# Rescheduled projection phase: order and PSUM banks of the V, third Q/K chunk and output projections, with the x split and Q/K evacuation moved to match

A Trainium2 kernel in raw Bass, reviewed for correctness before it was run.

## The reference

~~~python
import numpy as np
import jax
import jax.numpy as jnp
def _softmax(x, axis=-1):
    return jax.nn.softmax(x, axis=axis)
def _gelu(x):
    return jax.nn.gelu(x, approximate=True)
def _silu(x):
    return jax.nn.silu(x)
def _sigmoid(x):
    return jax.nn.sigmoid(x)
def _layernorm(x, axis=-1, eps=1e-05):
    m = jnp.mean(x, axis=axis, keepdims=True)
    v = jnp.var(x, axis=axis, keepdims=True)
    return (x - m) / jnp.sqrt(v + eps)
def _scatter_add(tgt, idx, src, axis=0):
    return tgt.at[idx].add(src)
def _segment_sum(src, seg, n):
    return jax.ops.segment_sum(src, seg, n)
kernel_name = 'mk_adj_resnorm_d1_adj_r2_b85545'
def setup_inputs(seed: int=0):
    np.random.seed(seed)
    _w = jnp.asarray
    def _rec_inputs():
        import jax
        import jax.numpy as jnp
        _gk = jax.random.key(seed)
        x = -0.0001538 + 1 * jax.random.normal(jax.random.fold_in(_gk, 1), (64, 128, 384), jnp.float32)
        _w = (1.0 + jnp.arange(128, dtype=jnp.float32)) ** (-0.5)
        _w = _w / _w.mean()
        _pij = jnp.clip(0.015625 * _w[:, None] * _w[None, :], 0.0, 1.0)
        _a = jax.random.uniform(jax.random.fold_in(_gk, 2), (64, 128, 128)) < _pij
        _a = jnp.logical_or(_a, jnp.swapaxes(_a, -1, -2))
        _a = jnp.logical_or(_a, jnp.eye(128, dtype=bool))
        _af = _a.astype(jnp.float32)
        _af = _af * jax.random.uniform(jax.random.fold_in(_gk, 3), (64, 128, 128), jnp.float32, 0.05, 4.42607)
        adj = _af
        return (x, adj)
    x, adj = _rec_inputs()
    def _L0_gnn_setup():
        import jax, jax.numpy as jnp
        import numpy as np
        NUM_HEADS = 12
        HIDDEN = 384
        HEAD = HIDDEN // NUM_HEADS
        SCALE = HIDDEN ** (-0.5)
        key = jax.random.key(seed)
        ks = jax.random.split(key, 8)
        B, N = (16, 256)
        std = HIDDEN ** (-0.5)
        return {'x': jax.random.normal(ks[0], (B, N, HIDDEN), dtype=jnp.float32), 'encoding_bias': jax.random.normal(ks[1], (B, N, N), dtype=jnp.float32), 'Wq': jax.random.normal(ks[2], (HIDDEN, HIDDEN), dtype=jnp.float32) * std, 'Wk': jax.random.normal(ks[3], (HIDDEN, HIDDEN), dtype=jnp.float32) * std, 'Wv': jax.random.normal(ks[4], (HIDDEN, HIDDEN), dtype=jnp.float32) * std, 'bv': jax.random.normal(ks[5], (HIDDEN,), dtype=jnp.float32) * 0.01, 'Wo': jax.random.normal(ks[6], (HIDDEN, HIDDEN), dtype=jnp.float32) * std, 'bo': jax.random.normal(ks[7], (HIDDEN,), dtype=jnp.float32) * 0.01}
    _L0_gnn_all = _L0_gnn_setup()
    _L0_gnn_in = {k: v for k, v in _L0_gnn_all.items() if k in ('Wq', 'Wk', 'Wv', 'bv', 'Wo', 'bo')}
    del _L0_gnn_all
    return {'x': x, 'adj': adj, 'L0_gnn_Wq': _L0_gnn_in['Wq'], 'L0_gnn_Wk': _L0_gnn_in['Wk'], 'L0_gnn_Wv': _L0_gnn_in['Wv'], 'L0_gnn_bv': _L0_gnn_in['bv'], 'L0_gnn_Wo': _L0_gnn_in['Wo'], 'L0_gnn_bo': _L0_gnn_in['bo']}
def reference(x, adj, L0_gnn_Wq, L0_gnn_Wk, L0_gnn_Wv, L0_gnn_bv, L0_gnn_Wo, L0_gnn_bo):
    import jax
    import jax.numpy as jnp
    def _L0_gnn_ref(x, encoding_bias, Wq, Wk, Wv, bv, Wo, bo):
        import jax, jax.numpy as jnp
        import numpy as np
        NUM_HEADS = 12
        HIDDEN = 384
        HEAD = HIDDEN // NUM_HEADS
        SCALE = HIDDEN ** (-0.5)
        B, N, _ = x.shape
        q = (x @ Wq.T).reshape(B, N, NUM_HEADS, HEAD)
        k = (x @ Wk.T).reshape(B, N, NUM_HEADS, HEAD)
        v = (x @ Wv.T + bv).reshape(B, N, NUM_HEADS, HEAD)
        a = jnp.einsum('bnhd,bmhd->bhnm', q, k) * SCALE + encoding_bias[:, None, :, :]
        pad_mask = jnp.all(a == 0, axis=-1)
        a = jnp.where(pad_mask[..., None], -jnp.inf, a)
        a = jax.nn.softmax(a, axis=-1)
        a = jnp.nan_to_num(a)
        o = jnp.einsum('bhnm,bmhd->bnhd', a, v).reshape(B, N, HIDDEN)
        return o @ Wo.T + bo
    x = _layernorm(x + _L0_gnn_ref(x, adj, L0_gnn_Wq, L0_gnn_Wk, L0_gnn_Wv, L0_gnn_bv, L0_gnn_Wo, L0_gnn_bo), axis=-1)
    return x
_drawn_inputs = setup_inputs
def setup_inputs(seed=0):
    import zlib
    import numpy as np
    out = dict(_drawn_inputs(seed))
    spreads = {}
    factors = {'L0_gnn_bv': 5.251, 'L0_gnn_bo': 5.795}
    for name, (base, spread) in spreads.items():
        noise = np.random.default_rng([zlib.crc32(name.encode()), seed]).standard_normal(out[name].shape)
        drawn = base * np.exp(spread * noise) if base else spread * noise
        out[name] = jnp.asarray(drawn.astype(out[name].dtype))
    for name, factor in factors.items():
        out[name] = (out[name] * factor).astype(out[name].dtype)
    return out
~~~

## The kernel before

This version passed the check below.

~~~python
from contextlib import ExitStack
import concourse.bass as bass
from concourse import mybir
F32 = mybir.dt.float32
F32R = mybir.dt.float32r
ALU = mybir.AluOpType
ACT = mybir.ActivationFunctionType
AX_X = mybir.AxisListType.X
HEADS = 12
EPS = 1e-5
FLOAT_MAX = 3.4028234e38
GB = 4
def graph_attention(nc, x, xT, adj, wqT, wkT, wvT, woT, bv, bo, out):
    GRAPHS, N, HID = x.shape
    P = 128
    HD = HID // HEADS
    HC = P // HD
    PAIRS = HC // 2
    NC = HID // P
    GROUPS = GRAPHS // GB
    UNITS = NC * GB
    SCALE = float(HID) ** -0.5
    V_BANK = (1, 1, 0, 1)
    K_MOVES, Q_MOVES = 2 * HC, HC
    A_RING, E_RING, PS_RING = 3, 6, 2
    T_LAG, PV_LAG, O_LAG = 3, 4, 5
    assert N == P and HC * N == 512 and GB * N == 512
    ctx = ExitStack()
    with ctx:
        def sb(name, shape, dt=F32):
            return ctx.enter_context(nc.sbuf_tensor(name, shape, dt))
        def psum(name, shape):
            return ctx.enter_context(nc.psum_tensor(name, shape, F32))
        def sem(name):
            return ctx.enter_context(nc.semaphore(name))
        w_raw = sb("w_raw", [P, 2, NC, HID])
        w_hi = {w: sb(f"w{w}_hi", [P, NC, HID], F32R) for w in "qkvo"}
        w_lo = {w: sb(f"w{w}_lo", [P, NC, HID], F32R) for w in "qkvo"}
        bv_rows = sb("bv_rows", [P, HID])
        bo_rows = sb("bo_rows", [P, HID])
        ident = sb("ident", [P, P])
        zeros = sb("zeros", [P, P])
        neg_half = sb("neg_half", [P, GB])
        xT_raw = sb("xT_raw", [P, NC, GB * N])
        xT_hi = sb("xT_hi", [P, NC, GB * N], F32R)
        xT_lo = sb("xT_lo", [P, NC, GB * N], F32R)
        adj_raw = sb("adj_raw", [P, GB, N])
        neg_adj = sb("neg_adj", [P, GB, N])
        q_parts = sb("q_parts", [P, 2, 2, GB * N], F32R)
        k_parts = sb("k_parts", [P, 2, 2, GB * N], F32R)
        q_stack = sb("q_stack", [P, NC, 2, PAIRS, GB * N], F32R)
        k_stack = [sb(f"k_stack{c}", [P, PAIRS, GB, 2, N], F32R) for c in range(NC)]
        v = sb("v", [P, GB, HID])
        neg_logits = sb("neg_logits", [P, A_RING, HC, N])
        probs = sb("probs", [P, E_RING, HC, N])
        probs_T = sb("probs_T", [P, PS_RING, HC, N])
        neg_max = sb("neg_max", [P, E_RING, HC])
        abs_max = sb("abs_max", [P, E_RING, HC])
        exp_sum = sb("exp_sum", [P, E_RING, HC])
        inv_sum = sb("inv_sum", [P, E_RING, HC])
        row_scale = sb("row_scale", [P, E_RING, HC])
        oT_hi = sb("oT_hi", [P, NC, GB * N], F32R)
        oT_lo = sb("oT_lo", [P, NC, GB * N], F32R)
        x_rows = sb("x_rows", [P, GB, HID])
        y = sb("y", [P, GB, HID])
        stats = sb("stats", [P, GB, 6])
        mean_var = sb("mean_var", [P, GB, 2])
        var_eps = sb("var_eps", [P, GB])
        inv_std = sb("inv_std", [P, GB])
        ps_scores = [psum(f"ps_scores{i}", [P, HC * N]) for i in range(2)]
        ps_probsT = [psum(f"ps_probsT{i}", [P, HC * N]) for i in range(2)]
        ps_oT = [psum(f"ps_oT{i}", [P, HC * N]) for i in range(2)]
        ps_proj = [psum(f"ps_proj{i}", [P, 512]) for i in range(2)]
        w_loaded = [sem(f"w_loaded_{w}") for w in "kqvo"]
        rows_loaded = sem("rows_loaded")
        w_split_hi = sem("w_split_hi")
        w_split_lo = sem("w_split_lo")
        wq_scaled = sem("wq_scaled")
        consts_ready = sem("consts_ready")
        ident_zeroed = sem("ident_zeroed")
        stacks_zeroed = sem("stacks_zeroed")
        xT_loaded = sem("xT_loaded")
        x_loaded = sem("x_loaded")
        adj_loaded = sem("adj_loaded")
        k_moved = [sem(f"k_moved{c}") for c in range(NC)]
        q_moved = [sem(f"q_moved{c}") for c in range(NC)]
        stored = sem("stored")
        xT_hi_done = sem("xT_hi_done")
        xT_lo_done = sem("xT_lo_done")
        neg_adj_done = sem("neg_adj_done")
        bo_added = sem("bo_added")
        qk_product = sem("qk_product")
        qk_hi_done = sem("qk_hi_done")
        qk_lo_done = sem("qk_lo_done")
        v_product = sem("v_product")
        v_done = sem("v_done")
        scores_done = sem("scores_done")
        logits_done = sem("logits_done")
        abs_done = sem("abs_done")
        exp_done = sem("exp_done")
        inv_done = sem("inv_done")
        row_scale_done = sem("row_scale_done")
        probs_scaled = sem("probs_scaled")
        transposed = sem("transposed")
        probs_T_done = sem("probs_T_done")
        values_done = sem("values_done")
        oT_hi_done = sem("oT_hi_done")
        oT_lo_done = sem("oT_lo_done")
        out_product = sem("out_product")
        y_done = sem("y_done")
        stats_done = sem("stats_done")
        mean_done = sem("mean_done")
        var_eps_done = sem("var_eps_done")
        inv_std_done = sem("inv_std_done")
        normed = sem("normed")
        def at(g, a_group, i):
            return g * a_group + (i + 1)
        def unit(g, u, prev, cur):
            if u >= UNITS:
                return None
            if u < 0:
                return (g - 1, u + UNITS) if prev else None
            return (g, u) if cur else None
        def bodies(engine, body):
            body(-1, prev=False, cur=False, nxt=True)
            body(0, prev=False, cur=True, nxt=True)
            with engine.Fori(1, GROUPS - 1) as g:
                body(g, prev=True, cur=True, nxt=True)
            body(GROUPS - 1, prev=True, cur=True, nxt=False)
            body(GROUPS, prev=True, cur=False, nxt=False)
        def two_units(t, u):
            b = u % GB - 1
            return t[:, b * N:(b + 2) * N]
        block = ctx.enter_context(nc.Block())
        @block.sync
        def _(sp):
            def load_xT(g):
                sp.dma_start(xT_raw[:], xT[bass.ds(g, 1)].rearrange("o p c n -> (o p) c n")).then_inc(xT_loaded, 16)
            def load_adj(g):
                sp.dma_start(adj_raw[:], adj[bass.ds(g * GB, GB)].rearrange("b n m -> n b m")).then_inc(adj_loaded, 16)
            def load_x(g):
                sp.dma_start(x_rows[:], x[bass.ds(g * GB, GB)].rearrange("b n d -> n b d")).then_inc(x_loaded, 16)
            def move_k(g, c):
                sp.wait_ge(qk_lo_done, at(g, 2 * NC, 2 * c))
                for h in range(HC):
                    pair, j = divmod(h, 2)
                    for r in range(2):
                        row = r * P // 2 + j * HD
                        src = k_parts[h * HD:(h + 1) * HD, c % 2, r].rearrange("p (b m) -> p b m", b=GB)
                        sp.dma_start(k_stack[c][row:row + HD, pair, :, j].bitcast(F32),
                                     src.bitcast(F32)).then_inc(k_moved[c], 16)
            def move_q(g, c):
                sp.wait_ge(qk_lo_done, at(g, 2 * NC, 2 * c + 1))
                half = P // 2
                for pair in range(PAIRS):
                    for r in range(2):
                        sp.dma_start(q_stack[r * half:(r + 1) * half, c, :, pair].bitcast(F32),
                                     q_parts[pair * half:(pair + 1) * half, c % 2].bitcast(F32)).then_inc(q_moved[c], 16)
            w_dram = {"k": wkT, "q": wqT, "v": wvT, "o": woT}
            for i, w in enumerate("kq"):
                sp.dma_start(w_raw[:, i], w_dram[w].rearrange("(c p) n -> p c n", p=P)).then_inc(w_loaded[i], 16)
                if i == 0:
                    load_xT(0)
            load_adj(0)
            sp.dma_start(bv_rows[:], bv.partition_broadcast(P)).then_inc(rows_loaded, 16)
            sp.dma_start(bo_rows[:], bo.partition_broadcast(P)).then_inc(rows_loaded, 16)
            for i, w in ((2, "v"), (3, "o")):
                sp.wait_ge(w_split_lo, i - 1)
                sp.dma_start(w_raw[:, i % 2], w_dram[w].rearrange("(c p) n -> p c n", p=P)).then_inc(w_loaded[i], 16)
            sp.wait_ge(stacks_zeroed, NC)
            def store(g, b):
                sp.wait_ge(normed, at(g, GB, b))
                sp.dma_start(out[bass.ds(g * GB + b, 1)].rearrange("o n d -> (o n) d"), y[:, b]).then_inc(stored, 16)
            def body(g, prev, cur, nxt):
                if nxt and cur:
                    sp.wait_ge(xT_hi_done, at(g, NC, NC - 1))
                    sp.wait_ge(xT_lo_done, at(g, NC, NC - 1))
                    load_xT(g + 1)
                    sp.wait_ge(neg_adj_done, at(g, GB, GB - 1))
                    load_adj(g + 1)
                if cur:
                    move_k(g, 2)
                    move_q(g, 2)
                    if prev:
                        sp.wait_ge(y_done, at(g - 1, GB, GB - 1))
                    load_x(g)
                if nxt:
                    move_k(g + 1, 0)
                    move_q(g + 1, 0)
                if prev:
                    store(g - 1, 0)
                if nxt:
                    move_k(g + 1, 1)
                if prev:
                    store(g - 1, 1)
                    store(g - 1, 2)
                if nxt:
                    move_q(g + 1, 1)
                if prev:
                    store(g - 1, 3)
            bodies(sp, body)
            sp.wait_ge(stored, 16 * GRAPHS)
        @block.gpsimd
        def _(pool):
            nc.gpsimd.memset(ident[:], 0.0).then_inc(ident_zeroed, 1)
            nc.gpsimd.memset(zeros[:], 0.0).then_inc(consts_ready, 1)
            nc.gpsimd.memset(neg_half[:], -0.5).then_inc(consts_ready, 1)
            pool.wait_ge(ident_zeroed, 1)
            nc.gpsimd.affine_select(out=ident[:], in_=ident[:], compare_op=ALU.not_equal, fill=1.0, base=0,
                                    pattern=[[-1, P]], channel_multiplier=1).then_inc(consts_ready, 1)
            for c in range(NC):
                nc.gpsimd.memset(k_stack[c][:].rearrange("p i b j m -> p (i b j m)").bitcast(F32), 0.0) \
                    .then_inc(stacks_zeroed, 1)
            pool.wait_ge(consts_ready, 3)
            pool.wait_ge(adj_loaded, 16)
            for b in range(GB):
                nc.gpsimd.tensor_tensor(neg_adj[:, b], zeros[:], adj_raw[:, b], ALU.subtract).then_inc(neg_adj_done, 1)
            pool.wait_ge(rows_loaded, 32)
            def body(g, prev, cur, nxt):
                for s in range(UNITS):
                    if nxt and 4 <= s < 4 + NC:
                        kc = s - 4
                        pool.wait_ge(xT_hi_done, at(g + 1, NC, kc))
                        nc.gpsimd.tensor_tensor(xT_lo[:, kc], xT_raw[:, kc], xT_hi[:, kc].bitcast(F32),
                                                ALU.subtract).then_inc(xT_lo_done, 1)
                    if prev and s < GB:
                        if s == 0:
                            pool.wait_ge(x_loaded, g * 16)
                        nc.gpsimd.tensor_tensor(x_rows[:, s], x_rows[:, s], bo_rows[:], ALU.add).then_inc(bo_added, 1)
                    if nxt and cur and s >= UNITS - GB:
                        b = s - (UNITS - GB)
                        if b == 0:
                            pool.wait_ge(adj_loaded, (g + 2) * 16)
                        pool.wait_ge(logits_done, at(g, UNITS, s))
                        nc.gpsimd.tensor_tensor(neg_adj[:, b], zeros[:], adj_raw[:, b], ALU.subtract) \
                            .then_inc(neg_adj_done, 1)
                    if prev and s == 8:
                        pool.wait_ge(var_eps_done, at(g - 1, 1, 0))
                        nc.gpsimd.tensor_tensor(inv_std[:], var_eps[:], neg_half[:], ALU.pow).then_inc(inv_std_done, 1)
                    if cur:
                        pool.wait_ge(row_scale_done, at(g, UNITS, s))
                        e = probs[:, s % E_RING]
                        nc.gpsimd.tensor_tensor(e, e, row_scale[:, s % E_RING].unsqueeze(2).to_broadcast([P, HC, N]),
                                                ALU.mult).then_inc(probs_scaled, 1)
            bodies(pool, body)
        @block.scalar
        def _(act):
            def exp_unit(g, u):
                act.wait_ge(logits_done, at(g, UNITS, u))
                r = u % E_RING
                for h in range(HC):
                    last = nc.scalar.activation(probs[:, r, h], neg_logits[:, u % A_RING, h], ACT.Exp, scale=-1.0,
                                                bias=neg_max[:, r, h:h + 1], accum_out=exp_sum[:, r, h:h + 1])
                last.then_inc(exp_done, 1)
            def qk_hi(g, c, is_q, bank):
                act.wait_ge(qk_product, at(g, 2 * NC, 2 * c + is_q))
                moved, moves, parts = (q_moved, Q_MOVES, q_parts) if is_q else (k_moved, K_MOVES, k_parts)
                if c == 2:
                    act.wait_ge(moved[0], (g + 1) * 16 * moves)
                elif not (isinstance(g, int) and g == 0):
                    act.wait_ge(moved[2 if c == 0 else 1], g * 16 * moves)
                nc.scalar.copy(parts[:, c % 2, 0], ps_proj[bank][:]).then_inc(qk_hi_done, 1)
            def body(g, prev, cur, nxt):
                for s in range(UNITS):
                    if (s - O_LAG) % 2 == 1 and (w := unit(g, s - O_LAG, prev, cur)):
                        gw, u = w
                        c = u // GB
                        act.wait_ge(values_done, at(gw, UNITS, u))
                        if c == 0 and not (gw is g and not prev):
                            act.wait_ge(out_product, at(gw - 1, GB, u % GB))
                        nc.scalar.copy(two_units(oT_hi[:, c], u), two_units(ps_oT[(u // 2) % 2], 2 * ((u // 2) % 2) + 1)) \
                            .then_inc(oT_hi_done, 1)
                    if w := unit(g, s - T_LAG, prev, cur):
                        gw, u = w
                        act.wait_ge(transposed, at(gw, UNITS, u))
                        if u >= PS_RING or not (gw is g and not prev):
                            act.wait_ge(values_done, at(gw, UNITS, u - PS_RING))
                        nc.scalar.copy(probs_T[:, u % PS_RING].rearrange("p h n -> p (h n)"),
                                       ps_probsT[u % 2][:]).then_inc(probs_T_done, 1)
                    if nxt and s >= 8:
                        qk_hi(g + 1, (s - 8) // 2, s % 2, s % 2)
                    if cur:
                        if s >= E_RING or prev:
                            act.wait_ge(transposed, at(g, UNITS, s - E_RING))
                        exp_unit(g, s)
                    if cur and s in (0, 1):
                        qk_hi(g, 2, s, 0)
            bodies(act, body)
        @block.vector
        def _(dve):
            for i, w in enumerate("kqvo"):
                raw = w_raw[:, i % 2]
                dve.wait_ge(w_loaded[i], 16)
                if w == "q":
                    nc.vector.tensor_scalar(raw, raw, -SCALE, None, ALU.mult).then_inc(wq_scaled, 1)
                    dve.wait_ge(wq_scaled, 1)
                nc.vector.tensor_copy(w_hi[w][:], raw).then_inc(w_split_hi, 1)
                dve.wait_ge(w_split_hi, i + 1)
                nc.vector.tensor_tensor(w_lo[w][:], raw, w_hi[w][:].bitcast(F32), ALU.subtract).then_inc(w_split_lo, 1)
                if i == 1:
                    dve.wait_ge(xT_loaded, 16)
                    for kc in range(NC):
                        nc.vector.tensor_copy(xT_hi[:, kc], xT_raw[:, kc]).then_inc(xT_hi_done, 1)
            def logits_waits(g, u):
                dve.wait_ge(scores_done, at(g, UNITS, u))
                if u < GB:
                    dve.wait_ge(neg_adj_done, at(g, GB, u))
            def minus_logits(u):
                b = u % GB
                for h in range(HC):
                    last = nc.vector.tensor_tensor_reduce(
                        out=neg_logits[:, u % A_RING, h], in0=ps_scores[u % 2][:, h * N:(h + 1) * N],
                        in1=neg_adj[:, b], scale=1.0, scalar=FLOAT_MAX, op0=ALU.add, op1=ALU.min,
                        accum_out=neg_max[:, u % E_RING, h:h + 1])
                last.then_inc(logits_done, 1)
            def qk_lo(g, c, is_q, bank):
                dve.wait_ge(qk_hi_done, at(g, 2 * NC, 2 * c + is_q))
                parts = q_parts if is_q else k_parts
                hi, lo = parts[:, c % 2, 0], parts[:, c % 2, 1]
                nc.vector.tensor_tensor(lo, ps_proj[bank][:], hi.bitcast(F32), ALU.subtract).then_inc(qk_lo_done, 1)
            def residual(g, b, later):
                dve.wait_ge(out_product, at(g, GB, b))
                dve.wait_ge(bo_added, at(g, GB, b))
                if b == 0 and later:
                    dve.wait_ge(stored, g * GB * 16)
                nc.vector.tensor_tensor(y[:, b], ps_proj[b % 2][:, 0:HID], x_rows[:, b], ALU.add).then_inc(y_done, 1)
                dve.wait_ge(y_done, at(g, GB, b))
                nc.vector.bn_stats(stats[:, b], y[:, b]).then_inc(stats_done, 1)
                dve.wait_ge(w_split_lo, 4)
                dve.wait_ge(stats_done, at(g, GB, b))
                nc.vector.bn_aggr(mean_var[:, b], stats[:, b]).then_inc(mean_done, 1)
            def body(g, prev, cur, nxt):
                for s in range(UNITS):
                    if (s - O_LAG) % 2 == 1 and (w := unit(g, s - O_LAG, prev, cur)):
                        gw, u = w
                        c = u // GB
                        dve.wait_ge(oT_hi_done, at(gw, UNITS // 2, u // 2))
                        nc.vector.tensor_tensor(two_units(oT_lo[:, c], u),
                                                two_units(ps_oT[(u // 2) % 2], 2 * ((u // 2) % 2) + 1),
                                                two_units(oT_hi[:, c], u).bitcast(F32), ALU.subtract).then_inc(oT_lo_done, 1)
                    if cur:
                        logits_waits(g, s)
                    w = unit(g, s - 1, prev, cur)
                    if w:
                        gw, u = w
                        r = u % E_RING
                        dve.wait_ge(exp_done, at(gw, UNITS, u))
                        nc.vector.reciprocal(inv_sum[:, r], exp_sum[:, r]).then_inc(inv_done, 1)
                    if cur:
                        minus_logits(s)
                    if w:
                        dve.wait_ge(inv_done, at(gw, UNITS, u))
                        dve.wait_ge(abs_done, at(gw, UNITS, u))
                        nc.vector.scalar_tensor_tensor(out=row_scale[:, r], in0=abs_max[:, r], scalar=0.0,
                                                       in1=inv_sum[:, r], op0=ALU.is_gt, op1=ALU.mult) \
                            .then_inc(row_scale_done, 1)
                    if cur and 1 <= s <= GB:
                        b = s - 1
                        dve.wait_ge(v_product, at(g, GB, b))
                        if b == 0 and not prev:
                            dve.wait_ge(rows_loaded, 32)
                        if prev:
                            dve.wait_ge(values_done, at(g - 1, UNITS, UNITS - GB + b))
                        nc.vector.tensor_tensor(v[:, b], ps_proj[V_BANK[b]][:, 0:HID], bv_rows[:], ALU.add).then_inc(v_done, 1)
                    if prev and 5 <= s < 5 + GB - 1:
                        residual(g - 1, s - 5, later=not (isinstance(g, int) and g == 1))
                    if prev and s == 8:
                        dve.wait_ge(mean_done, at(g - 1, GB, GB - 1))
                        nc.vector.tensor_scalar(var_eps[:], mean_var[:, :, 1], EPS, None, ALU.add).then_inc(var_eps_done, 1)
                    if nxt and s >= 8:
                        qk_lo(g + 1, (s - 8) // 2, s % 2, s % 2)
                    if cur:
                        dve.wait_ge(logits_done, at(g, UNITS, s))
                        nc.vector.tensor_reduce(abs_max[:, s % E_RING], neg_logits[:, s % A_RING], AX_X, ALU.max,
                                                apply_absolute_value=True).then_inc(abs_done, 1)
                    if cur and s in (0, 1):
                        qk_lo(g, 2, s, 0)
                    if prev and s == 7:
                        residual(g - 1, GB - 1, later=False)
                    if nxt and s == 4 and cur:
                        dve.wait_ge(xT_loaded, (g + 2) * 16)
                        dve.wait_ge(v_product, at(g, GB, GB - 1))
                        for kc in range(NC):
                            nc.vector.tensor_copy(xT_hi[:, kc], xT_raw[:, kc]).then_inc(xT_hi_done, 1)
                    for b in {9: (0,), 10: (1, 2), 11: (3,)}.get(s, ()) if prev else ():
                        dve.wait_ge(inv_std_done, at(g - 1, 1, 0))
                        nc.vector.tensor_scalar(y[:, b], y[:, b], mean_var[:, b, 0:1], inv_std[:, b:b + 1],
                                                ALU.subtract, ALU.mult).then_inc(normed, 1)
            bodies(dve, body)
        @block.tensor
        def _(pe):
            def three_passes(ps, stationary, moving, lo_ready=None):
                (s_hi, s_lo), (m_hi, m_lo) = stationary, moving
                pairs = [(s_hi, m_hi), (s_lo, m_hi), (s_hi, m_lo)]
                for n, (a, b) in enumerate(pairs):
                    if n == 2 and lo_ready:
                        pe.wait_ge(*lo_ready)
                    for kc in range(NC):
                        last = pe.matmul(ps, a(kc), b(kc), start=(n == 0 and kc == 0),
                                         stop=(n == 2 and kc == NC - 1))
                return last
            def project_qk(g, c, is_q, bank, first=False):
                w = "q" if is_q else "k"
                cols = slice(c * P, (c + 1) * P)
                three_passes(ps_proj[bank][:],
                             (lambda kc: w_hi[w][:, kc, cols], lambda kc: w_lo[w][:, kc, cols]),
                             (lambda kc: xT_hi[:, kc], lambda kc: xT_lo[:, kc]),
                             lo_ready=(xT_lo_done, at(g, NC, NC - 1)) if first else None).then_inc(qk_product, 1)
            def project_v(g, b):
                nodes = slice(b * N, (b + 1) * N)
                three_passes(ps_proj[V_BANK[b]][:, 0:HID],
                             (lambda kc: xT_hi[:, kc, nodes], lambda kc: xT_lo[:, kc, nodes]),
                             (lambda kc: w_hi["v"][:, kc], lambda kc: w_lo["v"][:, kc])).then_inc(v_product, 1)
            def project_out(g, b):
                pe.wait_ge(oT_lo_done, at(g, UNITS // 2, UNITS // 2 - 2 + b // 2))
                nodes = slice(b * N, (b + 1) * N)
                three_passes(ps_proj[b % 2][:, 0:HID],
                             (lambda kc: oT_hi[:, kc, nodes], lambda kc: oT_lo[:, kc, nodes]),
                             (lambda kc: w_hi["o"][:, kc], lambda kc: w_lo["o"][:, kc])).then_inc(out_product, 1)
            def scores(g, u, prev):
                c, b = divmod(u, GB)
                if b == 0:
                    pe.wait_ge(k_moved[c], (g + 1) * 16 * K_MOVES)
                    pe.wait_ge(q_moved[c], (g + 1) * 16 * Q_MOVES)
                if u >= 2 or prev:
                    pe.wait_ge(logits_done, at(g, UNITS, u - 2))
                for pair in range(PAIRS):
                    cols = slice(pair * 2 * N, (pair + 1) * 2 * N)
                    for part in range(2):
                        last = pe.matmul(ps_scores[u % 2][:, cols], q_stack[:, c, part, pair, b * N:(b + 1) * N],
                                         k_stack[c][:, pair, b].rearrange("p j m -> p (j m)"),
                                         start=(part == 0), stop=(part == 1))
                last.then_inc(scores_done, 1)
            def transposes(g, u, first):
                pe.wait_ge(probs_scaled, at(g, UNITS, u))
                if not first:
                    pe.wait_ge(probs_T_done, at(g, UNITS, u - 2))
                for h in range(HC):
                    last = pe.transpose(ps_probsT[u % 2][:, h * N:(h + 1) * N], probs[:, u % E_RING, h], ident[:])
                last.then_inc(transposed, 1)
            def values(g, u, first):
                c, b = divmod(u, GB)
                pe.wait_ge(probs_T_done, at(g, UNITS, u))
                if c == 0:
                    pe.wait_ge(v_done, at(g, GB, b))
                half = (u // 2) % 2
                if u % 2 == 0 and not first:
                    pe.wait_ge(oT_lo_done, at(g, UNITS // 2, u // 2 - 2))
                col = (2 * half + u % 2) * N
                for h in range(HC):
                    ch = (c * HC + h) * HD
                    last = pe.matmul(ps_oT[half][h * HD:(h + 1) * HD, col:col + N], v[:, b, ch:ch + HD],
                                     probs_T[:, u % PS_RING, h], start=True, stop=True)
                last.then_inc(values_done, 1)
            def body(g, prev, cur, nxt):
                for s in range(UNITS):
                    if cur:
                        scores(g, s, prev)
                    if w := unit(g, s - T_LAG, prev, cur):
                        transposes(*w, first=w[0] is g and not prev and w[1] < 2)
                    if w := unit(g, s - PV_LAG, prev, cur):
                        values(*w, first=w[0] is g and not prev and w[1] < 4)
                    if cur and s == 0:
                        pe.wait_ge(qk_lo_done, at(g, 2 * NC, 2))
                        project_qk(g, 2, 0, 0)
                        pe.wait_ge(w_split_lo, 3)
                        pe.wait_ge(qk_lo_done, at(g, 2 * NC, 3))
                        project_v(g, 0)
                    if cur and s == 1:
                        pe.wait_ge(qk_lo_done, at(g, 2 * NC, 4))
                        project_qk(g, 2, 1, 0)
                        pe.wait_ge(v_done, at(g, GB, 0))
                        project_v(g, 1)
                    if cur and s == 2:
                        pe.wait_ge(qk_lo_done, at(g, 2 * NC, 5))
                        project_v(g, 2)
                    if cur and s == 3:
                        pe.wait_ge(v_done, at(g, GB, 1))
                        project_v(g, 3)
                    if prev and 4 <= s < 4 + GB:
                        b = s - 4
                        if b >= 2:
                            pe.wait_ge(y_done, at(g - 1, GB, b - 2))
                        elif cur:
                            pe.wait_ge(v_done, at(g, GB, b + 2))
                        else:
                            pe.wait_ge(y_done, at(g - 2, GB, b + 2))
                        if b == 0:
                            pe.wait_ge(w_split_lo, 4)
                        project_out(g - 1, b)
                    if nxt and s in (7, 8):
                        if prev:
                            pe.wait_ge(y_done, at(g - 1, GB, s - 5))
                        elif cur:
                            pe.wait_ge(v_done, at(g, GB, s - 5))
                        elif s == 7:
                            pe.wait_ge(w_split_lo, 2)
                        if s == 7:
                            pe.wait_ge(xT_hi_done, at(g + 1, NC, NC - 1))
                        project_qk(g + 1, 0, s - 7, s - 7, first=(s == 7))
                    if nxt and s in (9, 10):
                        pe.wait_ge(qk_lo_done, at(g + 1, 2 * NC, s - 9))
                        project_qk(g + 1, 1, s - 9, s - 9)
            pe.wait_ge(consts_ready, 3)
            bodies(pe, body)
def kernel(x, adj, L0_gnn_Wq, L0_gnn_Wk, L0_gnn_Wv, L0_gnn_bv, L0_gnn_Wo, L0_gnn_bo):
    import numpy as np
    import concourse.bacc as bacc
    from concourse.bass_utils import run_bass_kernel_spmd
    x = np.ascontiguousarray(x)
    graphs, n, hid = x.shape
    xT = x.reshape(graphs // GB, GB, n, hid // 128, 128).transpose(0, 4, 3, 1, 2)
    arrays = {
        "x": x,
        "xT": np.ascontiguousarray(xT).reshape(graphs // GB, 128, hid // 128, GB * n),
        "adj": np.ascontiguousarray(adj),
        "wqT": np.ascontiguousarray(np.asarray(L0_gnn_Wq).T),
        "wkT": np.ascontiguousarray(np.asarray(L0_gnn_Wk).T),
        "wvT": np.ascontiguousarray(np.asarray(L0_gnn_Wv).T),
        "woT": np.ascontiguousarray(np.asarray(L0_gnn_Wo).T),
        "bv": np.ascontiguousarray(L0_gnn_bv),
        "bo": np.ascontiguousarray(L0_gnn_bo),
    }
    nc = bacc.Bacc("TRN2", target_bir_lowering=False, num_devices=1)
    args = [nc.dram_tensor(f"in_{name}", a.shape, mybir.dt.from_np(a.dtype), kind="ExternalInput").ap()
            for name, a in arrays.items()]
    args.append(nc.dram_tensor("out", x.shape, F32, kind="ExternalOutput").ap())
    graph_attention(nc, *args)
    r = run_bass_kernel_spmd(nc, [{f"in_{name}": a for name, a in arrays.items()}], core_ids=[0])
    return r.results[0]["out"]
~~~

## The change

The change reorders the projections within each group's twelve-step schedule. V is projected first in steps 0 to 3, the third Q/K chunk moves to steps 4 and 5, and the output projection runs in steps 4 to 7 on banks given by `OUT_BANK`. The next group's first Q/K chunks then start at step 8, and their evacuation on ScalarE and VectorE trails by one step, with the last one crossing into the next body. The x^T split for the next group moves from step 4 to step 6, after the last product that reads the old x^T, so that each projection finds its bank already drained and the engines wait less on one another.

~~~diff
--- before.py
+++ after.py
@@ -19,9 +19,9 @@
     NC = HID // P
     GROUPS = GRAPHS // GB
     UNITS = NC * GB
     SCALE = float(HID) ** -0.5
-    V_BANK = (1, 1, 0, 1)
+    OUT_BANK = (1, 1, 0, 1)
     K_MOVES, Q_MOVES = 2 * HC, HC
     A_RING, E_RING, PS_RING = 3, 6, 2
     T_LAG, PV_LAG, O_LAG = 3, 4, 5
     assert N == P and HC * N == 512 and GB * N == 512
@@ -217,10 +217,9 @@
                 nc.gpsimd.tensor_tensor(neg_adj[:, b], zeros[:], adj_raw[:, b], ALU.subtract).then_inc(neg_adj_done, 1)
             pool.wait_ge(rows_loaded, 32)
             def body(g, prev, cur, nxt):
                 for s in range(UNITS):
-                    if nxt and 4 <= s < 4 + NC:
-                        kc = s - 4
+                    for kc in {6: (0, 1), 7: (2,)}.get(s, ()) if nxt else ():
                         pool.wait_ge(xT_hi_done, at(g + 1, NC, kc))
                         nc.gpsimd.tensor_tensor(xT_lo[:, kc], xT_raw[:, kc], xT_hi[:, kc].bitcast(F32),
                                                 ALU.subtract).then_inc(xT_lo_done, 1)
                     if prev and s < GB:
@@ -276,16 +275,18 @@
                         if u >= PS_RING or not (gw is g and not prev):
                             act.wait_ge(values_done, at(gw, UNITS, u - PS_RING))
                         nc.scalar.copy(probs_T[:, u % PS_RING].rearrange("p h n -> p (h n)"),
                                        ps_probsT[u % 2][:]).then_inc(probs_T_done, 1)
-                    if nxt and s >= 8:
-                        qk_hi(g + 1, (s - 8) // 2, s % 2, s % 2)
+                    if nxt and s >= 9:
+                        qk_hi(g + 1, (s - 9) // 2, (s - 9) % 2, (s - 9) % 2)
+                    if cur and s == 0:
+                        qk_hi(g, 1, 1, 1)
                     if cur:
                         if s >= E_RING or prev:
                             act.wait_ge(transposed, at(g, UNITS, s - E_RING))
                         exp_unit(g, s)
-                    if cur and s in (0, 1):
-                        qk_hi(g, 2, s, 0)
+                    if cur and s in (4, 5):
+                        qk_hi(g, 2, s - 4, 0)
             bodies(act, body)
         @block.vector
         def _(dve):
             for i, w in enumerate("kqvo"):
@@ -317,14 +318,14 @@
                 dve.wait_ge(qk_hi_done, at(g, 2 * NC, 2 * c + is_q))
                 parts = q_parts if is_q else k_parts
                 hi, lo = parts[:, c % 2, 0], parts[:, c % 2, 1]
                 nc.vector.tensor_tensor(lo, ps_proj[bank][:], hi.bitcast(F32), ALU.subtract).then_inc(qk_lo_done, 1)
-            def residual(g, b, later):
+            def residual(g, b, bank, later):
                 dve.wait_ge(out_product, at(g, GB, b))
                 dve.wait_ge(bo_added, at(g, GB, b))
                 if b == 0 and later:
                     dve.wait_ge(stored, g * GB * 16)
-                nc.vector.tensor_tensor(y[:, b], ps_proj[b % 2][:, 0:HID], x_rows[:, b], ALU.add).then_inc(y_done, 1)
+                nc.vector.tensor_tensor(y[:, b], ps_proj[bank][:, 0:HID], x_rows[:, b], ALU.add).then_inc(y_done, 1)
                 dve.wait_ge(y_done, at(g, GB, b))
                 nc.vector.bn_stats(stats[:, b], y[:, b]).then_inc(stats_done, 1)
                 dve.wait_ge(w_split_lo, 4)
                 dve.wait_ge(stats_done, at(g, GB, b))
@@ -353,34 +354,35 @@
                         dve.wait_ge(abs_done, at(gw, UNITS, u))
                         nc.vector.scalar_tensor_tensor(out=row_scale[:, r], in0=abs_max[:, r], scalar=0.0,
                                                        in1=inv_sum[:, r], op0=ALU.is_gt, op1=ALU.mult) \
                             .then_inc(row_scale_done, 1)
+                    if cur and s == 0:
+                        qk_lo(g, 1, 1, 1)
                     if cur and 1 <= s <= GB:
                         b = s - 1
                         dve.wait_ge(v_product, at(g, GB, b))
                         if b == 0 and not prev:
                             dve.wait_ge(rows_loaded, 32)
                         if prev:
                             dve.wait_ge(values_done, at(g - 1, UNITS, UNITS - GB + b))
-                        nc.vector.tensor_tensor(v[:, b], ps_proj[V_BANK[b]][:, 0:HID], bv_rows[:], ALU.add).then_inc(v_done, 1)
-                    if prev and 5 <= s < 5 + GB - 1:
-                        residual(g - 1, s - 5, later=not (isinstance(g, int) and g == 1))
+                        nc.vector.tensor_tensor(v[:, b], ps_proj[b % 2][:, 0:HID], bv_rows[:], ALU.add).then_inc(v_done, 1)
+                    if prev and 5 <= s < 5 + GB:
+                        b = s - 5
+                        residual(g - 1, b, OUT_BANK[b], later=not (isinstance(g, int) and g == 1))
                     if prev and s == 8:
                         dve.wait_ge(mean_done, at(g - 1, GB, GB - 1))
                         nc.vector.tensor_scalar(var_eps[:], mean_var[:, :, 1], EPS, None, ALU.add).then_inc(var_eps_done, 1)
-                    if nxt and s >= 8:
-                        qk_lo(g + 1, (s - 8) // 2, s % 2, s % 2)
+                    if nxt and s >= 9:
+                        qk_lo(g + 1, (s - 9) // 2, (s - 9) % 2, (s - 9) % 2)
                     if cur:
                         dve.wait_ge(logits_done, at(g, UNITS, s))
                         nc.vector.tensor_reduce(abs_max[:, s % E_RING], neg_logits[:, s % A_RING], AX_X, ALU.max,
                                                 apply_absolute_value=True).then_inc(abs_done, 1)
-                    if cur and s in (0, 1):
-                        qk_lo(g, 2, s, 0)
-                    if prev and s == 7:
-                        residual(g - 1, GB - 1, later=False)
-                    if nxt and s == 4 and cur:
+                    if cur and s in (4, 5):
+                        qk_lo(g, 2, s - 4, 0)
+                    if nxt and s == 6 and cur:
                         dve.wait_ge(xT_loaded, (g + 2) * 16)
-                        dve.wait_ge(v_product, at(g, GB, GB - 1))
+                        dve.wait_ge(qk_product, at(g, 2 * NC, 2 * NC - 1))
                         for kc in range(NC):
                             nc.vector.tensor_copy(xT_hi[:, kc], xT_raw[:, kc]).then_inc(xT_hi_done, 1)
                     for b in {9: (0,), 10: (1, 2), 11: (3,)}.get(s, ()) if prev else ():
                         dve.wait_ge(inv_std_done, at(g - 1, 1, 0))
@@ -407,15 +409,15 @@
                              (lambda kc: xT_hi[:, kc], lambda kc: xT_lo[:, kc]),
                              lo_ready=(xT_lo_done, at(g, NC, NC - 1)) if first else None).then_inc(qk_product, 1)
             def project_v(g, b):
                 nodes = slice(b * N, (b + 1) * N)
-                three_passes(ps_proj[V_BANK[b]][:, 0:HID],
+                three_passes(ps_proj[b % 2][:, 0:HID],
                              (lambda kc: xT_hi[:, kc, nodes], lambda kc: xT_lo[:, kc, nodes]),
                              (lambda kc: w_hi["v"][:, kc], lambda kc: w_lo["v"][:, kc])).then_inc(v_product, 1)
-            def project_out(g, b):
+            def project_out(g, b, bank):
                 pe.wait_ge(oT_lo_done, at(g, UNITS // 2, UNITS // 2 - 2 + b // 2))
                 nodes = slice(b * N, (b + 1) * N)
-                three_passes(ps_proj[b % 2][:, 0:HID],
+                three_passes(ps_proj[bank][:, 0:HID],
                              (lambda kc: oT_hi[:, kc, nodes], lambda kc: oT_lo[:, kc, nodes]),
                              (lambda kc: w_hi["o"][:, kc], lambda kc: w_lo["o"][:, kc])).then_inc(out_product, 1)
             def scores(g, u, prev):
                 c, b = divmod(u, GB)
@@ -460,48 +462,57 @@
                         transposes(*w, first=w[0] is g and not prev and w[1] < 2)
                     if w := unit(g, s - PV_LAG, prev, cur):
                         values(*w, first=w[0] is g and not prev and w[1] < 4)
                     if cur and s == 0:
-                        pe.wait_ge(qk_lo_done, at(g, 2 * NC, 2))
+                        pe.wait_ge(w_split_lo, 4)
+                    if cur and s < GB:
+                        if s < 2:
+                            pe.wait_ge(qk_lo_done, at(g, 2 * NC, 2 + s))
+                        else:
+                            pe.wait_ge(v_done, at(g, GB, s - 2))
+                        project_v(g, s)
+                    if cur and s == 4:
+                        pe.wait_ge(v_done, at(g, GB, 2))
                         project_qk(g, 2, 0, 0)
-                        pe.wait_ge(w_split_lo, 3)
-                        pe.wait_ge(qk_lo_done, at(g, 2 * NC, 3))
-                        project_v(g, 0)
-                    if cur and s == 1:
+                    if prev and s == 4:
+                        if cur:
+                            pe.wait_ge(v_done, at(g, GB, 3))
+                        else:
+                            pe.wait_ge(y_done, at(g - 2, GB, 3))
+                        project_out(g - 1, 0, 1)
+                    if cur and s == 5:
                         pe.wait_ge(qk_lo_done, at(g, 2 * NC, 4))
                         project_qk(g, 2, 1, 0)
-                        pe.wait_ge(v_done, at(g, GB, 0))
-                        project_v(g, 1)
-                    if cur and s == 2:
-                        pe.wait_ge(qk_lo_done, at(g, 2 * NC, 5))
-                        project_v(g, 2)
-                    if cur and s == 3:
-                        pe.wait_ge(v_done, at(g, GB, 1))
-                        project_v(g, 3)
-                    if prev and 4 <= s < 4 + GB:
-                        b = s - 4
-                        if b >= 2:
-                            pe.wait_ge(y_done, at(g - 1, GB, b - 2))
+                    if prev and s == 5:
+                        pe.wait_ge(y_done, at(g - 1, GB, 0))
+                        project_out(g - 1, 1, 1)
+                    if prev and s == 6:
+                        if cur:
+                            pe.wait_ge(qk_lo_done, at(g, 2 * NC, 5))
+                        else:
+                            pe.wait_ge(y_done, at(g - 2, GB, 2))
+                        project_out(g - 1, 2, 0)
+                    if prev and s == 7:
+                        pe.wait_ge(y_done, at(g - 1, GB, 1))
+                        project_out(g - 1, 3, 1)
+                    if nxt and s == 8:
+                        pe.wait_ge(xT_hi_done, at(g + 1, NC, NC - 1))
+                        if prev:
+                            pe.wait_ge(y_done, at(g - 1, GB, 2))
                         elif cur:
-                            pe.wait_ge(v_done, at(g, GB, b + 2))
+                            pe.wait_ge(qk_lo_done, at(g, 2 * NC, 5))
                         else:
-                            pe.wait_ge(y_done, at(g - 2, GB, b + 2))
-                        if b == 0:
-                            pe.wait_ge(w_split_lo, 4)
-                        project_out(g - 1, b)
-                    if nxt and s in (7, 8):
+                            pe.wait_ge(w_split_lo, 2)
+                        project_qk(g + 1, 0, 0, 0, first=True)
+                    if nxt and s == 9:
                         if prev:
-                            pe.wait_ge(y_done, at(g - 1, GB, s - 5))
+                            pe.wait_ge(y_done, at(g - 1, GB, 3))
                         elif cur:
-                            pe.wait_ge(v_done, at(g, GB, s - 5))
-                        elif s == 7:
-                            pe.wait_ge(w_split_lo, 2)
-                        if s == 7:
-                            pe.wait_ge(xT_hi_done, at(g + 1, NC, NC - 1))
-                        project_qk(g + 1, 0, s - 7, s - 7, first=(s == 7))
-                    if nxt and s in (9, 10):
-                        pe.wait_ge(qk_lo_done, at(g + 1, 2 * NC, s - 9))
-                        project_qk(g + 1, 1, s - 9, s - 9)
+                            pe.wait_ge(v_done, at(g, GB, 3))
+                        project_qk(g + 1, 0, 1, 1)
+                    if nxt and s >= 10:
+                        pe.wait_ge(qk_lo_done, at(g + 1, 2 * NC, s - 10))
+                        project_qk(g + 1, 1, s % 2, s % 2)
             pe.wait_ge(consts_ready, 3)
             bodies(pe, body)
 def kernel(x, adj, L0_gnn_Wq, L0_gnn_Wk, L0_gnn_Wv, L0_gnn_bv, L0_gnn_Wo, L0_gnn_bo):
     import numpy as np
~~~

## The check

The check is the build for the chip, then a run in the instruction-level simulator with its race detector on. The run must end, and the outputs must be finite and agree with the reference within bounds. The ways it can end:

A. it passes
B. a data race: two accesses to the same memory (SBUF, PSUM or DRAM) that nothing orders, a PSUM bank conflict among them
C. a semaphore race: a wait that different increments can meet, or an increment or clear that is not ordered with a wait and can change what the wait sees
D. deadlock or hang: instructions wait on each other for ever, whether the build finds the cycle, the simulator stops, or the run times out
E. NaN or inf turns up in an output or on the way
F. wrong values: finite, but they differ from the reference by more than the check allows
G. a read of memory that was never written or still holds another tile's data, or an access out of bounds
H. the build refuses the kernel: no space, an operand or instruction that the hardware rules do not allow, or a check of the builder such as low-precision accumulation
I. the chip stops the program with an error

## The review, before the run

The numbers used are UNITS = 12, GB = 4, NC = 3 and GROUPS = 16. The bodies are -1 (nxt only), 0, the loop 1..14, 15 (no nxt) and 16 (prev only).

**ps_proj banks (highest risk).** Each reuse was followed through a steady body.

Bank 0:
- c1 K (step 10 of the previous body) is drained by `qk_lo` at step 11. `project_v(g, 0)` waits for `qk_lo_done` index 2, which is that drain.
- V2 waits for `v_done` 0, and c2 K waits for `v_done` 2.
- c2 Q waits for `qk_lo_done` index 4.
- Output 2 waits for index 5.
- The next c0 K waits for `y_done(g-1, 2)`, and the next c1 K for index 0 of g+1.

Bank 1:
- c1 Q is drained at step 0 of the next body. V1 waits for index 3.
- V3 waits for `v_done` 1, and output 0 for `v_done` 3.
- Output 1 waits for `y_done` 0, and output 3 for `y_done` 1.
- The next c0 Q waits for `y_done` 3, and c1 Q for index 1.

The PE banks 1, 1, 0, 1 for the outputs equal `OUT_BANK`, which `residual` reads. ScalarE and VectorE reads of one bank are ordered by `qk_hi_done`.

**Edge bodies.**
- Body 0 uses `qk_lo_done` index 5 and `v_done` 3 where no residual exists; these are the last users of banks 0 and 1.
- Body 16 uses `y_done(g-2, 3)` for bank 1 and `y_done(g-2, 2)` for bank 0. Both match body 15's last outputs.
- Body -1 needs only `w_split_lo` 2 and the xT split.

**Counts.** `qk_product`, `qk_hi_done` and `qk_lo_done` still rise in the order c0k, c0q, c1k, c1q, c2k, c2q. Three drains fall in body g-1 and three in body g. Body -1 yields three for group 0, body 0 completes it, and body 15 adds the last three for group 15. `v_done`, `out_product` and `y_done` keep b order.

**xT_hi and xT_lo.** The last reader of group g is now c2 Q at step 5. VectorE overwrites xT_hi at step 6 after `dve.wait_ge(qk_product, at(g, 2 * NC, 2 * NC - 1))`, which is 6g+6; every `project_v` precedes it on PE. Pool's earlier read of xT_hi is ordered too, because PE had waited for `xT_lo_done`. Pool overwrites xT_lo only after `xT_hi_done`. `load_xT(g+1)` waits for both splits of group g.

**q_parts, k_parts and the stacks.** c1 Q now reaches ScalarE at step 0 with `moved[1] >= g*16*moves`, which is the previous group's move. c2 still waits for `moved[0]` of its own group. Rewrites of each stack follow a product that PE issues after the last scores on the old content.

**Deadlock.** The doubtful place is SP, where `move_q(g + 1, 1)` now waits for a drain in body g+1 and holds back `store(g-1, 3)` and the next `load_xT`.
- - VectorE step 0 needs scores 0, which needs `moved[0]`, issued earlier on SP.
- The stalled store is needed at step 5 (`stored`), the c1 Q move at step 4 and the new xT at step 6. All come after step 0.
- In step 4 PE issues c2 K before waiting for `v_done` 3, and VectorE produces `v_done` 3 before its c2 K drain. There is no cycle.
- Pool at step 7 waits only for VectorE steps 6 and 7. PE at step 8 waits for Pool step 7.
- Scores 8 needs c2 moved, and its drains are at steps 4 and 5.

**Other buffers.**
- oT_hi for units 1 and 3 still waits for `out_product` 1 and 3, produced at steps 5 and 7.
- v[:, b] waits for `values_done(g-1, 8+b)`.
- `residual` 3 at step 8 precedes the `mean_done` wait and `var_eps` in program order, and Pool and normalisation come after.
- `w_split_lo` 4 at step 0 depends only on VectorE's prologue and loads.

**Numerics and shapes.** Operands and passes are unchanged. A Q/K product writes all 512 columns of its bank before they are read, with `start` on the first matmul.

Least trust: the c1 Q path that now crosses the body boundary through PE, ScalarE, VectorE and SP. Its waits hold in bodies -1, 0, 1, 14 and 15.

Chances: A 92%, B 3%, C 1%, D 2%, E 0.3%, F 0.7%, G 0.3%, H 0.5%, I 0.2%.
Forecast: A

## The result

The version passed the check.

## Why

The run ended with the race detector on and the outputs agreed with the reference. No run with a part left out is shown, so the account below comes from the code. None of the variants described below with "would" was run.

**PSUM projection banks.** In a steady body, bank 0 carries V0, V2, c2 K, c2 Q, output 2, then the next group's c0 K and c1 K. Bank 1 carries V1, V3, outputs 0, 1 and 3, then c0 Q and c1 Q. Each writer on PE waits for the drain of the previous user:
- V0 and V1 wait with `pe.wait_ge(qk_lo_done, at(g, 2 * NC, 2 + s))`.
- V2 and V3 wait with `pe.wait_ge(v_done, at(g, GB, s - 2))`.
- Output 2 waits for `qk_lo_done` index 5.
- The next c0 K and c0 Q wait for `y_done` 2 and 3.

`qk_lo_done` also covers ScalarE's read, because `qk_lo` first waits for `qk_hi_done`. The outputs use banks 1, 1, 0, 1 on PE, and `residual` reads `OUT_BANK[b]`. Had `residual` kept `b % 2`, output 0 would have been read from bank 0 while c2 Q could be written there.

**Edge bodies.** `qk_lo_done` ends at 16 × 6 = 96 and `v_done` at 16 × 4 = 64. In body 16 the waits for a current group would ask for 102 and 68, which never come. The `else` branches use `y_done(g - 2, ...)` instead, and indices 3 and 2 name body 15's last users of banks 1 and 0.

**x split.** The last PE read of the old xT_hi is now c2 Q at step 5. VectorE rewrites it at step 6 after `dve.wait_ge(qk_product, at(g, 2 * NC, 2 * NC - 1))`. The order is in fact held twice: at step 5 VectorE has already run `qk_lo(g, 2, 1, 0)`, which follows that product through ScalarE. With the block left at step 4 on its old `v_product` wait, the overwrite would not have been ordered with c2 Q. Pool then rewrites xT_lo only after `xT_hi_done`.

**c1 Q across the body boundary.** PE makes the product at step 11. ScalarE and VectorE drain it at step 0 of the next body, before any V drain. In code order, PE's wait for index 3 stands at step 1, ahead of V1, and VectorE's wait for V1 stands at step 2. With the VectorE drain placed after that step 2 wait, PE would wait for the drain and VectorE for V1, for ever.

SP's `move_q(g + 1, 1)` now blocks until that drain, with a store, the next x^T load and the rest of SP's queue behind it. VectorE reaches the drain with chunk 0 of the new group and its adj and x^T loads, all of which SP issued earlier. What is held back is needed later: the c1 Q move by scores 4, the store by `residual` 0 at step 5, the x^T load by the split at step 6, the adj load by Pool's step 8, and the c2 moves by scores 8.

**Residual 3.** It moved to step 8, in front of the wait for `mean_done` in the same step. VectorE itself raises `mean_done` inside `residual`. Placed behind that wait, it would have made VectorE wait for itself.

**q_parts and k_parts.** c2 reuses slot 0 only after ScalarE waits for `moved[0]` of its own group. c0 of the next group waits for `moved[2]`.

The evidence does not settle whether every wait is needed, since the step 6 `qk_product` wait looks redundant. Nor does it show whether the new schedule is faster.

## On a chip

A simulator pass does not show the numerics or the speed on a chip: the Trainium skill's page "ScalarE: Activation LUTs" gives a measured `exp` error of up to 165 ULP, and nothing shown says whether the simulator models that, or how it treats the float32r products. No time on a chip is shown, so whether the reordering removes stalls is open.

## The review in hindsight

The forecast of A was right. Two steps decided it. The first was the bank-by-bank list of users, with the wait that separates each pair, continued into bodies 0 and 16 where some of the loop's waits do not apply. The second was the check of SP: the review saw that `move_q(g + 1, 1)` now waits for a drain in the following body, named the store and the `load_xT` stuck behind it, and showed that these and the c1 Q move are needed only after VectorE's step 0. It also named that c1 Q path as the place of least trust, which is the part the change stretched furthest.

One statement is loose. "Pool at step 7 waits only for VectorE steps 6 and 7" holds up to the last xT_lo split. Step 7 of Pool then ends with `pool.wait_ge(row_scale_done, at(g, UNITS, s))`, and VectorE gives row scale 7 at its step 8. No cycle follows: the split comes before that wait in the code, and PE issues scores 8 before it waits for xT_lo.

For xT_hi the review credited the `qk_product` wait alone. VectorE's own drain of c2 Q at step 5 already orders the overwrite, so that place was safer than stated.

## What to carry to other kernels

When a change reorders work on shared PSUM banks, list the users of each bank in the new order and find, for each pair of neighbours, the wait for the earlier one's drain. Repeat the list for the first and last bodies, and compare each awaited count with the total that is ever raised. When a drain crosses a loop boundary, list everything queued behind the waiter on its in-order engine and check that none of it is needed before the drain. When the last reader of a buffer moves later, check that the overwrite is still ordered after it, and move the overwrite or its wait if it is not.
